# A change to a kernel

A Trainium2 kernel in raw Bass. Each change is traced through the code before it is run; then its result is given, and at the end why.

## The inputs

From the reference program:

~~~python
kernel_name = 'mk_decoder_postln_d1_seqx_r8_cbb2b7'
~~~

The reference program's inputs, by name, type and shape:

~~~text
x: float32 [32, 128, 128]
ctx_1024: float32 [32, 128, 128]
mask_Bx1xSxS2_bk1: bool [32, 1, 128, 128]
L0_attn_w_in: float32 [812, 128]
L0_attn_w_out: float32 [128, 256]
L0_attn_dt_bias: float32 [4]
L0_attn_D: float32 [4]
L0_xattn_Wq: float32 [128, 128]
L0_xattn_bq: float32 [128]
L0_xattn_Wk: float32 [128, 128]
L0_xattn_bk: float32 [128]
L0_xattn_Wv: float32 [128, 128]
L0_xattn_bv: float32 [128]
L0_xattn_Wo: float32 [128, 128]
L0_xattn_bo: float32 [128]
L0_ffn_gate_w: float32 [16, 128]
L0_ffn_gate_bias: float32 [16]
L0_ffn_Wg: float32 [16, 64, 128]
L0_ffn_Wu: float32 [16, 64, 128]
L0_ffn_Wd: float32 [16, 128, 64]
L0_ffn_Ws_g: float32 [128, 128]
L0_ffn_Ws_u: float32 [128, 128]
L0_ffn_Ws_d: float32 [128, 128]
~~~

## The kernel

This version passes the check below. Parts that the changes do not touch are left out, as marked.

~~~python
from contextlib import ExitStack
import concourse.bass as bass
from concourse import mybir
F32 = mybir.dt.float32
F32R = mybir.dt.float32r
BF16 = mybir.dt.bfloat16
U8 = mybir.dt.uint8
ALU = mybir.AluOpType
ACT = mybir.ActivationFunctionType
AX_X = mybir.AxisListType.X
P = 128
NSEQ = 32
GS = 4
NG = NSEQ // GS
GT = GS * P
D_INNER = 256
HEADS = 4
HD = D_INNER // HEADS
ROT = 32
PLAIN = P - ROT
# ... lines 21 to 28 left out
XD = P // XH
# ... lines 30 to 39 left out
class Sem:
    def __init__(self, ctx, nc, name, n=1, by=1):
        self.sem = ctx.enter_context(nc.semaphore(name))
# ... lines 43 to 45 left out
    def at(self, g, k=0):
        return (g * self.n + (2 * self.n + k + 1)) * self.by
class DmaSem:
    def __init__(self, ctx, nc, name, dmas=1):
        self.sem = [ctx.enter_context(nc.semaphore(f"{name}{k}")) for k in range(2)]
# ... lines 51 to 54 left out
    def at(self, g, par):
        return g * (self.step // 2) + self.step * (4 - par) // 2
# ... lines 57 to 68 left out
def bc(ap, shape):
    return ap.to_broadcast(shape)
def residual_dve(dve, g, bank, other, normed, done, passed, res, stats, mv, times=1.0):
    residual_sum(dve, g, bank, other, normed, done, res, times)
    statistics(dve, g, done, passed, res, stats, mv)
def residual_sum(dve, g, bank, other, normed, done, res, times=1.0):
# ... lines 75 to 77 left out
def statistics(dve, g, done, passed, res, stats, mv):
    dve.wait_ge(done.sem, done.at(g, 0))
    for b in range(GS):
        dve.bn_stats(stats[:, b, :], res[:, b, :]).then_inc(done.sem, 1)
    dve.wait_ge(done.sem, done.at(g, GS))
    dve.sem_inc(passed, 1)
    for b in range(GS):
        dve.bn_aggr(mv[:, b, :], stats[:, b, :]).then_inc(done.sem, 1)
def normalise_pool(pool, g, res_ready, done, res, mv, rstd, norm_c, out, out_free=None):
    pool.wait_ge(res_ready.sem, res_ready.at(g, 2 * GS))
    pool.tensor_tensor(rstd[:, :], mv[:, :, 1], norm_c[:, 0, :], ALU.add).then_inc(done.sem, 1)
    pool.tensor_tensor(res[:, :, :], res[:, :, :], bc(mv[:, :, 0:1], [P, GS, P]), ALU.subtract).then_inc(done.sem, 1)
# ... lines 90 to 94 left out
    pool.tensor_tensor(out, res[:, :, :], bc(rstd[:, :, None], [P, GS, P]), ALU.mult).then_inc(done.sem, 1)
# ... lines 96 to 100 left out
def projection_tensors(ctx, nc, t):
    def sb(name, shape, dt=F32):
        return ctx.enter_context(nc.sbuf_tensor(name, shape, dt))
    def sem(name, n=1):
        return Sem(ctx, nc, name, n)
# ... lines 106 to 112 left out
    a.dram = [nc.dram_tensor(n, (2, 2, KEPT, P, 2 * P), BF16, kind="Internal").ap() for n in ("q_scratch", "k_scratch")]
    a.first = sb("q_stack0", [P, 2, XH // 2, 2 * P], BF16), sb("k_stack0", [P, 2, XH // 2, 2 * P], BF16)
    a.ones = ctx.enter_context(nc.semaphore("k_stack0_ones"))
# ... lines 116 to 119 left out
    a.mm = sem("q_mm"), sem("k_mm")
# ... lines 121 to 128 left out
def x1T_hi(act, a, g, bank):
    act.wait_ge(a.p_x.sem, a.p_x.at(g))
    act.wait_ge(a.mm[0].sem, a.mm[0].at(g - 1))
    act.activation(a.xT_hl[:, 0, :], bank[:, :], ACT.Copy).then_inc(a.a_x.sem, 1)
# ... lines 133 to 135 left out
def x1T_lo(dve, a, g, bank):
    dve.wait_ge(a.a_x.sem, a.a_x.at(g))
    dve.tensor_tensor(a.xT_hl[:, 1, :], bank[:, :], a.xT_hl[:, 0, :].bitcast(F32), ALU.subtract).then_inc(a.v_x.sem, 1)
def part_first(act, a, g, par, which, bank):
    act.wait_ge(a.mm[which].sem, a.mm[which].at(g))
    act.wait_ge(a.stored[which].sem[1 - par], a.stored[which].at(g - 1, 1 - par))
    act.activation(a.part[which][:, 0, :], bank[:, :], ACT.Identity, bias=a.bqk[:, which:which + 1]).then_inc(a.act[which].sem, 1)
# ... lines 143 to 156 left out
        mm = pe.transpose(bank[:, b * P:(b + 1) * P], src[:, b, :], t["ident32"][:, :])
# ... lines 158 to 162 left out
        mm = pe.matmul(bank[:, :], a.wqk_hl[:, which, w, :], src[:, v, :], start=(n == 0), stop=(n == 2))
    mm.then_inc(a.mm[which].sem, 1)
def store_parts(sp, a, g, par, which):
# ... lines 166 to 168 left out
    part, rows, done = a.part[which], a.dram[which][par], a.stored[which].sem[par]
    first = 1 - which
    for half in range(2):
        tok = slice(half * 2 * P, half * 2 * P + 2 * P)
        sp.dma_start(rows[half, first:first + 3].rearrange("r p t -> p r t"), part[:, :, tok]).then_inc(done, 16)
    sp.dma_start(rows[:, 3 * which].rearrange("h p t -> p h t"), part[:, 0, :].rearrange("p (h t) -> p h t", h=2)).then_inc(done, 16)
def stack(sp, a, par, half, which, tile):
    rows = a.dram[which][par, half].rearrange("r (e j c) t -> j r e (c t)", e=XD, j=2)
# ... lines 177 to 182 left out
def mixer_output(pe, t, g, bank):
    pe.wait_ge(t["y_gated"].sem, t["y_gated"].at(g, 1))
    pe.wait_ge(t["x1_res"].sem, t["x1_res"].at(g - 1, 0))
    for b in range(GS):
        for k in range(2):
            mm = pe.matmul(bank[:, b * P:(b + 1) * P], t["y"][:, k, b * P:(b + 1) * P], t["w_out"][:, k, :],
                           start=(k == 0), stop=(k == 1))
    mm.then_inc(t["out_mm"].sem, 1)
def mixer(nc, t, d, psum, a):
    with ExitStack() as ctx:
        def sb(name, shape, dt=F32):
            return ctx.enter_context(nc.sbuf_tensor(name, shape, dt))
        def sem(name, n=1, by=1):
            return Sem(ctx, nc, name, n, by)
        ident, ident32, norm_c = t["ident"], t["ident32"], t["norm_c"]
        xT = t["x2"]
# ... lines 199 to 205 left out
        soft = sb("soft", [P, NSEQ, 2 * HEADS])
        gate = sb("gate", [P, NSEQ, HEADS])
        ngate = sb("ngate", [P, NSEQ, HEADS])
        shares = sb("shares", [P, NSEQ, 2, HEADS])
        gamma, beta = shares[:, :, 0, :], shares[:, :, 1, :]
        decay = sb("decay", [P, NSEQ, HEADS])
        alpha = sb("alpha", [P, NSEQ, HEADS])
        upto_s = sb("neg_sums", [P, NSEQ, HEADS])
        sum_rows = sb("sum_rows", [P, P])
        half_dt = sb("half_dt", [P, NSEQ, HEADS])
        th = sb("th", [P, NSEQ, ROT])
        w_loaded, const = sem("w_loaded", 1, 16), sem("const")
        wprep = sem("wprep")
        expo = sb("expo", [P, 2, HEADS, P])
        xhl = sb("xhl", [P, 2, 2, GS, P + 1], F32R)
        turns = sb("turns", [P, GS, HEADS, 2, ROT])
        ang, frac = sb("ang", [P, 2, GT]), sb("frac", [P, 2, GT])
        trig = sb("trig", [P, 2, GT])
        whole = trig
        s_hi, s_lo = sem("x_hi"), sem("x_lo")
        s_coef, s_share, s_alpha = (ctx.enter_context(nc.semaphore(n)) for n in ("exponents_pool", "shares_pool", "alpha_ready"))
        s_turns, s_theta, s_ang = sem("turns_ready", 2), sem("theta_mm", 2), sem("ang_ready", 2)
        s_whole, s_frac, s_trig = sem("whole_ready", 2), sem("frac_ready", 2), sem("trig_ready", 2)
        s_feat = sem("feat_mm", 6)
        s_hiz = sem("feat_act", 4)
        s_prod = sem("feat_dve", 8)
        s_row = [sem(f"row_loaded{b}", 1, 16) for b in range(GS)]
        s_sel = sem("row_causal", GS)
        s_sums, s_summed = (ctx.enter_context(nc.semaphore(n)) for n in ("sums_mm", "sums_copied"))
        s_stored = ctx.enter_context(nc.semaphore("rows_stored"))
        pool_passed = ctx.enter_context(nc.semaphore("mixer_pool_passed"))
# ... lines 237 to 259 stand in the diff
                act.wait_ge(s_frac.sem, s_frac.at(g, k))
                act.wait_ge(s_prod.sem, s_prod.at(g - 1, 3))
                act.activation(trig[:, k, :], frac[:, k, :], ACT.Sin, scale=TWO_PI).then_inc(s_trig.sem, 1)
        def split_hi(act, g, par):
            act.wait_ge(s_y.sem, s_y.at(g - 2, 3))
            act.sem_inc(act_passed, 1)
            act.activation(xhl[:, par, 0, :, 1:], xT[:, bass.ds(g * GS, GS), :], ACT.Copy).then_inc(s_hi.sem, 1)
        def steps_of(pool, g):
            pool.wait_ge(s_theta.sem, s_theta.at(g - 1, 1))
            for cs in range(2):
                pool.tensor_tensor(turns[:, :, :, cs, :],
                                   bc(th[:, bass.ds(g * GS, GS), None, :], [P, GS, HEADS, ROT]),
                                   bc(half_dt[:, bass.ds(g * GS, GS), :, None], [P, GS, HEADS, ROT]),
                                   ALU.mult).then_inc(s_turns.sem, 1)
        def fractions(dve, g):
            dve.wait_ge(s_ang.sem, s_ang.at(g, 1))
            dve.wait_ge(s_prod.sem, s_prod.at(g - 1, 3))
            dve.tensor_scalar(whole[:, :, :], ang[:, :, :], ROUND, -ROUND, ALU.add, ALU.add).then_inc(s_whole.sem, 2)
            dve.wait_ge(s_whole.sem, s_whole.at(g, 1))
            dve.wait_ge(s_trig.sem, s_trig.at(g - 1, 1))
            dve.tensor_tensor(frac[:, :, :], ang[:, :, :], whole[:, :, :], ALU.subtract).then_inc(s_frac.sem, 2)
        def split_lo(dve, g, par):
            dve.wait_ge(s_hi.sem, s_hi.at(g))
# ... lines 283 to 292 stand in the diff
                                   upto[:, :], start=True, stop=True)
# ... lines 294 to 300 stand in the diff
                m = (P, P, PLAIN, PLAIN, P, P)[c]
                w = w_feat[:, :, c, 0:m] if c < 4 else w_z[:, :, (c - 4) * P:(c - 3) * P]
                for n, (i, v) in enumerate(((0, 0), (0, 1), (1, 0))):
                    mm = pe.matmul(bank[0:m, :], w[:, i, :], xhl[:, par, v, :, 1:], start=(n == 0), stop=(n == 2))
                mm.then_inc(s_feat.sem, 1)
        def exponents(pool, half):
            dec = decay[:, HALVES[half], :]
            pool.tensor_tensor(dec, dec, soft[:, HALVES[half], 0:4], ALU.mult).then_inc(s_coef, 1)
        def coefficients(pool, half):
            seqs, dt = HALVES[half], soft[:, HALVES[half], 0:4]
            pool.tensor_tensor(gamma[:, seqs, :], gate[:, seqs, :], dt, ALU.mult).then_inc(s_share, 1)
            pool.wait_ge(s_share, 3 * half + 1)
            pool.tensor_tensor(ngate[:, seqs, :], dt, gamma[:, seqs, :], ALU.subtract).then_inc(s_share, 1)
        def sums(pe, half, bank):
            dec = decay[:, HALVES[half], :].rearrange("p b h -> p (b h)")
            pe.wait_ge(s_coef, half + 1)
            pe.matmul(bank[64 * half:64 * half + 64, 0:P], dec, upto[:, :], start=True, stop=True)
            pe.matmul(bank[:, P:P + 64], upto[:, :], dec, start=True, stop=True).then_inc(s_sums, 1)
        def sums_out(act, half, bank):
            rows_of = slice(64 * half, 64 * half + 64)
            act.wait_ge(s_sums, half + 1)
            act.activation(sum_rows[rows_of, :], bank[rows_of, 0:P], ACT.Copy).then_inc(s_summed, 1)
            act.activation(upto_s[:, HALVES[half], :].rearrange("p b h -> p (b h)"), bank[:, P:P + 64], ACT.Copy, scale=-1.0)\
                .then_inc(s_summed, 1)
        def store_sums(sp, half):
            rows_of = slice(64 * half, 64 * half + 64)
            sp.wait_ge(s_summed, 2 * half + 1)
            sp.dma_start(rows_dram[rows_of, :], sum_rows[rows_of, :]).then_inc(s_stored, 16)
        def load_row(sp, g, b):
            sp.wait_ge(s_exp.sem, s_exp.at(g - 1, HEADS * b + HEADS - 1))
            sp.dma_start(rows[:, b, :, :], rows_dram[bass.ds((g * GS + b) * HEADS, HEADS), :]
                         .rearrange("h t -> (h t)").partition_broadcast(P).rearrange("p (h t) -> p h t", h=HEADS))\
                .then_inc(s_row[b].sem, 16)
        def causal(pool, g, b):
            pool.wait_ge(s_row[b].sem, s_row[b].at(g))
            pool.sem_inc(pool_passed, 1)
            pool.affine_select(out=rows[:, b, :, :], in_=rows[:, b, :, :], compare_op=ALU.is_ge, fill=NEG, base=0,
                               pattern=[[0, HEADS], [1, P]], channel_multiplier=-1).then_inc(s_sel.sem, 1)
        def expos(act, g, b):
            act.wait_ge(s_sel.sem, s_sel.at(g, b))
            act.wait_ge(s_mix.sem, s_mix.at(g, b - 2))
            for h in range(HEADS):
                act.activation(expo[:, b % 2, h, :], rows[:, b, h, :], ACT.Exp,
# ... lines 344 to 347 left out
        def betas(pool, half):
# ... lines 349 to 351 left out
            pool.tensor_tensor(beta[:, seqs, :], ngate[:, seqs, :], alpha[:, seqs, :], ALU.mult).then_inc(s_share, 1)
        with ExitStack() as c1:
# ... lines 354 to 358 left out
            small = c1.enter_context(nc.sbuf_tensor("small", [P, NSEQ, SMALL], F32))
            e8 = c1.enter_context(nc.sbuf_tensor("e8", [P, NSEQ, 2 * HEADS], F32))
            s8 = c1.enter_context(nc.sbuf_tensor("s8", [P, NSEQ, 2 * HEADS], F32))
            q8 = c1.enter_context(nc.sbuf_tensor("q8", [P, NSEQ, 2 * HEADS], F32))
            p8 = c1.enter_context(nc.sbuf_tensor("p8", [P, NSEQ, 2 * HEADS], F32))
            wqk = c1.enter_context(nc.sbuf_tensor("wqk", [P, 2, P], F32))
            s_att = c1.enter_context(nc.semaphore("att_weights"))
            BIASED, DONE = (18, 36), (35, 53)
            s_xt = [c1.enter_context(nc.semaphore(f"xt_loaded{g}")) for g in range(NG)]
            s_mm = c1.enter_context(nc.semaphore("small_mm"))
            s_ev = c1.enter_context(nc.semaphore("small_copied"))
            s_act = c1.enter_context(nc.semaphore("small_act"))
            s_dve = c1.enter_context(nc.semaphore("small_dve"))
            s_pool = c1.enter_context(nc.semaphore("mixer_consts"))
            s_wl = c1.enter_context(nc.semaphore("mixer_weights"))
            s_win = c1.enter_context(nc.semaphore("w_in_loaded"))
            block = c1.enter_context(nc.Block())
            @block.sync
            def _(sp):
                sp.dma_start(w_in[:, :], d["w_inT"]).then_inc(s_win, 16)
                for g in range(NG):
                    sp.dma_start(xT[:, g * GS:(g + 1) * GS, :], d["xT"][:, g * GT:(g + 1) * GT]
# ... lines 381 to 386 left out
                sp.dma_start(a.cin[:, :, :], d["ctxT"][:, 0:2 * GT].rearrange("p (g t) -> p g t", t=GT)).then_inc(s_att, 16)
# ... lines 388 to 396 left out
            def _(pool):
# ... lines 398 to 404 left out
                pool.affine_select(out=upto[:, :], in_=scratch[:, :], compare_op=ALU.is_ge, fill=0.0, base=0,
                                   pattern=[[1, P]], channel_multiplier=-1).then_inc(s_pool, 1)
                pool.affine_select(out=ident[:, :], in_=scratch[:, :], compare_op=ALU.is_equal, fill=0.0, base=0,
                                   pattern=[[1, P]], channel_multiplier=-1).then_inc(s_pool, 1)
                pool.affine_select(out=ident32[:, :], in_=scratch[:, :], compare_op=ALU.is_equal, fill=0.0, base=0,
# ... lines 410 to 416 stand in the diff
                coefficients(pool, 0)
                betas(pool, 0)
                pool.wait_ge(s_dve, DONE[1])
                exponents(pool, 1)
            @block.tensor
            def _(pe):
                for s in (s_theta, s_feat, s_xx, s_g, s_y, s_o):
                    s.prime(pe)
                pe.wait_ge(s_win, 16)
                for g in range(NG):
# ... lines 427 to 429 left out
                    for b in range(GS):
                        mm = pe.matmul(psum[g % 2][:, b * SMALL:(b + 1) * SMALL], xT[:, g * GS + b, :],
                                       w_in[:, O_S:], start=True, stop=True)
                    mm.then_inc(s_mm, 1)
# ... lines 434 to 440 stand in the diff
            @block.scalar
            def _(act):
                for s in (s_hi, s_hiz, s_exp, s_ang, s_trig):
                    s.prime(act)
                act.wait_ge(s_xt[0], 16)
                split_hi(act, 0, 0)
                for half, seqs in enumerate(HALVES):
                    for g in range(half * NG // 2, (half + 1) * NG // 2):
                        act.wait_ge(s_mm, g + 1)
                        act.activation(small[:, g * GS:(g + 1) * GS, :], psum[g % 2][:, 0:GS * SMALL], ACT.Copy).then_inc(s_ev, 1)
# ... lines 451 to 457 left out
                sums_out(act, 0, PX0)
# ... lines 459 to 461 left out
                sums_out(act, 1, PX1)
            @block.vector
            def _(dve):
# ... lines 465 to 469 left out
                for s in (s_lo, s_prod, s_xg, s_mix, s_yg, s_whole, s_frac):
# ... lines 471 to 479 left out
                link(dve.tensor_tensor(w_dx32[:, :].rearrange("p (h e) -> p h e", h=HEADS),
                                       w_in[:, O_X:O_X + D_INNER].rearrange("p (h e) -> p h e", h=HEADS),
                                       bc(d_skip[:, :, None], [P, HEADS, HD]), ALU.mult))
                parts = [(w_feat[:, :, c, :].rearrange("p v (h r) -> p v h r", h=4), bc(w_in[:, None, o:o + ROT], [P, 4, ROT]))
                         for c, o in ((0, O_B), (1, O_C))]
                parts += [(w_feat[:, :, c, 0:PLAIN], w_in[:, o + ROT:o + P]) for c, o in ((2, O_B), (3, O_C))]
# ... lines 486 to 497 left out
                for half, seqs in enumerate(HALVES):
# ... lines 499 to 510 left out
                    link(dve.tensor_scalar(q, p, 1.0 / 13, None, ALU.mult))
                    for k in range(5, 0, -1):
                        link(dve.scalar_tensor_tensor(q, q, 1.0 / (2 * k + 1), p, ALU.add, ALU.mult))
                    link(dve.scalar_tensor_tensor(q, q, 1.0, s, ALU.add, ALU.mult))
                    link(dve.tensor_scalar(p, u, 0.0, None, ALU.max))
                    link(dve.scalar_tensor_tensor(u, q, 2.0, p, ALU.mult, ALU.add))
                    link(dve.tensor_scalar(half_dt[:, seqs, :], soft[:, seqs, 0:4], 0.5, None, ALU.mult))
                    link(dve.tensor_scalar(decay[:, seqs, :], soft[:, seqs, 4:8], -1.0, -A_FLOOR, ALU.mult, ALU.min))
                    assert steps[0] == DONE[half], steps
                fractions(dve, 0)
        xres = sb("xres0", [P, GS, P]), t["xres1"]
        b_rot = sb("b_rot", [P, 2, 2, GT])
        plain = sb("plain", [PLAIN, 2, 2, 2, GT], F32R)
        tz = sb("tz", [P, 2, 2, GT])
        mix = sb("mix", [P, 2, HEADS, P])
# ... lines 526 to 528 left out
        res, stats, mv, rstd = t["res"], t["stats"], t["mv"], t["rstd"]
        x1 = t["x1"]
        s_res, s_x1 = t["x1_res"], t["x1_out"]
        block = ctx.enter_context(nc.Block())
        @block.sync
        def _(sp):
# ... lines 535 to 537 left out
            for g in range(2):
                sp.dma_start(a.mask8[:, g, :].bitcast(mybir.dt.int32), d["mask"][:, g * GT:(g + 1) * GT])\
                    .then_inc(a.d_mask.sem[g], 16)
            sp.wait_ge(s_stored, 32)
            def group(g, par, left):
                sp.wait_ge(s_res.sem, s_res.at(g - 2, 0))
                sp.dma_start(xres[par][:, :, :], d["x"].rearrange("(b t) d -> t b d", t=P)[:, bass.ds(g * GS, GS), :])\
# ... lines 545 to 556 left out
            pairs(sp, group)
        @block.scalar
        def _(act):
            for s in (a.a_c, a.a_x, *a.act):
                s.prime(act)
# ... lines 562 to 568 stand in the diff
                    act.wait_ge(s_feat.sem, s_feat.at(g, 4 + k))
                    act.wait_ge(s_yg.sem, s_yg.at(g - 1, k))
                    act.activation(tz[:, 0, k, :], (P0, P1)[k][:, :], ACT.Tanh, scale=0.5).then_inc(s_hiz.sem, 1)
            def group(g, par, left):
                if left:
                    split_hi(act, g + 1, 1 - par)
                for b in range(GS):
# ... lines 576 to 581 left out
                    if not left and b == 0:
                        x1T_hi(act, a, 0, P0)
                        part_first(act, a, 0, 0, 1, P1)
                    if not left and b == 1:
                        part_second(act, a, 0, 1)
                        context_hi(act, a, 1, 1)
                        part_first(act, a, 0, 0, 0, P0)
                    if not left and b == 2:
                        part_second(act, a, 0, 0)
                        part_first(act, a, 1, 1, 1, P1)
                    if not left and b == 3:
                        part_second(act, a, 1, 1)
                        x1T_hi(act, a, 1, P0)
# ... lines 595 to 608 left out
        def _(pool):
            for s in (s_x1, *a.third):
# ... lines 611 to 615 left out
            def normalise(g):
                normalise_pool(pool, g, s_res, s_x1, res, mv, rstd, norm_c, x1[:, bass.ds(g * GS, GS), :])
            def group(g, par, left):
# ... lines 619 to 627 left out
                if left:
# ... lines 629 to 633 left out
                    if left == 2:
                        pool.wait_ge(s_frac.sem, s_frac.at(g + 2, 1))
# ... lines 636 to 647 left out
            for b in range(2):
                inputs_of(0, b)
            pairs(pool, group)
        @block.vector
        def _(dve):
# ... lines 653 to 667 stand in the diff
                    dve.tensor_tensor(plain[:, par, k, 1, :], (P0, P1)[k][0:PLAIN, :], plain[:, par, k, 0, :].bitcast(F32),
                                      ALU.subtract).then_inc(s_prod.sem, 1)
            def gates(g):
                for k in range(2):
                    dve.wait_ge(s_hiz.sem, s_hiz.at(g, 2 + k))
                    dve.wait_ge(s_yg.sem, s_yg.at(g - 1, k))
                    dve.scalar_tensor_tensor(tz[:, 1, k, :], tz[:, 0, k, :], 1.0, (P0, P1)[k][:, :], ALU.add, ALU.mult)\
                        .then_inc(s_prod.sem, 1)
            def inputs_of(g, b):
                dve.wait_ge(s_xx.sem, s_xx.at(g, b))
                dve.wait_ge(s_w.sem, s_w.at(g, b - 2))
                dve.tensor_tensor(xg[:, b % 2, :, :].rearrange("p s (h e) -> p (s h) e", h=HEADS),
                                  (PX0, PX1)[b % 2][:, :].rearrange("p (s h e) -> p (s h) e", s=2, h=HEADS),
                                  bc(shares[:, bass.ds(g * GS + b, 1), :, :].rearrange("p o s h -> p (o s h)")[:, :, None],
                                     [P, 2 * HEADS, HD]), ALU.mult).then_inc(s_xg.sem, 1)
            def group(g, par, left):
                if left:
                    split_lo(dve, g + 1, 1 - par)
# ... lines 686 to 696 stand in the diff
                        x1T_lo(dve, a, 0, P0)
                        part_rest(dve, a, 0, 1, P1)
                    if not left and b == 1:
                        context_lo(dve, a, 1, 1)
                        part_rest(dve, a, 0, 0, P0)
                    if not left and b == 3:
                        part_rest(dve, a, 1, 1, P1)
                        x1T_lo(dve, a, 1, P0)
# ... lines 705 to 710 left out
                dve.wait_ge(s_prod.sem, s_prod.at(g, 7))
                for k in range(2):
                    dve.scalar_tensor_tensor(y[:, k, :], tz[:, 1, k, :], 0.5, (PY0, PY1)[k][:, :], ALU.mult, ALU.mult)\
                        .then_inc(s_yg.sem, 1)
                if left:
                    gates(g + 1)
                    inputs_of(g + 1, 0)
                    if left == 1:
# ... lines 719 to 726 stand in the diff
            dve.wait_ge(s_share, 6)
            inputs_of(0, 0)
            pairs(dve, group)
        @block.tensor
        def _(pe):
            for s in (a.p_x, *a.mm):
                s.prime(pe)
            def tokens(g, par, b):
                bank = (PX0, PX1)[b % 2]
                pe.wait_ge(s_xg.sem, s_xg.at(g, b - 2))
                for shift in range(2):
                    for n, (a, v) in enumerate(((0, 0), (0, 1), (1, 0))):
                        mm = pe.matmul(bank[:, shift * D_INNER:(shift + 1) * D_INNER], xhl[:, par, a, b, 1 - shift:P + 1 - shift],
                                       w_x[:, v, :], start=(n == 0), stop=(n == 2))
                mm.then_inc(s_xx.sem, 1)
            def scores(g, par, b):
# ... lines 743 to 754 stand in the diff
            def skip(g, par):
                for k in range(2):
                    pe.wait_ge(s_yg.sem, s_yg.at(g - 1, k))
                    for n, (a, v) in enumerate(((0, 0), (0, 1), (1, 0))):
                        pe.matmul((PY0, PY1)[k][:, :], w_dx[:, a, k * P:(k + 1) * P], xhl[:, par, v, :, 1:],
                                  start=(n == 0), stop=False, skip_group_check=True)
            def back(g, b):
                pe.wait_ge(s_mix.sem, s_mix.at(g, b))
                pe.wait_ge(s_w.sem, s_w.at(g, b))
                for h in range(HEADS):
                    mm = pe.matmul((PY0, PY1)[h // 2][64 * (h % 2):64 * (h % 2) + 64, b * P:(b + 1) * P],
                                   w_tok[:, b % 2, h * HD:(h + 1) * HD], mix[:, b % 2, h, :],
                                   start=False, stop=True, skip_group_check=True)
                mm.then_inc(s_y.sem, 1)
            def group(g, par, left):
                if left:
                    theta(pe, g + 1)
                skip(g, par)
# ... lines 773 to 784 stand in the diff
                        project(pe, a, 0, 0, P0)
                    if not left and b == 2:
                        pe.wait_ge(a.dve[1].sem, a.dve[1].at(0))
                        project(pe, a, 1, 1, P1)
                if not left:
                    pe.wait_ge(a.dve[0].sem, a.dve[0].at(0))
                    transpose_x1(pe, a, t, x1[:, GS:2 * GS, :], P0)
# ... lines 792 to 794 left out
                if left:
                    tokens(g + 1, 1 - par, 0)
                if not left:
                    pe.wait_ge(a.dve[1].sem, a.dve[1].at(1))
# ... lines 799 to 805 stand in the diff
            pairs(pe, group)
def attention(nc, t, d, psum, a, e):
    NROW = NP * XD
    UNITS = 4
    DIAG = P + XD
    with ExitStack() as ctx:
        def sb(name, shape, dt=F32):
            return ctx.enter_context(nc.sbuf_tensor(name, shape, dt))
        def sem(name, n=1, by=1):
            return Sem(ctx, nc, name, n, by)
        def raw(name):
            return ctx.enter_context(nc.semaphore(name))
# ... lines 818 to 829 left out
        nmT = sb("nmT", [48, GT], BF16)
# ... lines 831 to 834 left out
        res, stats, mv, rstd = t["res"], t["stats"], t["mv"], t["rstd"]
        x1, x2, ident, ident32, norm_c = (t[k] for k in ("x1", "x2", "ident", "ident32", "norm_c"))
# ... lines 837 to 853 left out
        sp_passed, act_passed, dve_passed, pe_passed = raw("att_sp_passed"), raw("att_act_passed"), raw("att_dve_passed"), raw("att_pe_passed")
        pool_passed = raw("att_pool_passed")
        TT0, TT1, SS0, SS1, U0, U1, PF, PO = psum
# ... lines 857 to 861 left out
        def _(sp):
            def loads(g, par):
                sp.wait_ge(p_v.sem, p_v.at(g - 2))
                sp.dma_start(cin[:, par, :], d["ctxT"][:, bass.ds(g * GT, GT)]).then_inc(d_c.sem[par], 16)
# ... lines 866 to 967 left out
        def _(act):
# ... lines 969 to 976 left out
            def store_max(g, par, half):
                act.wait_ge(p_mt.sem, p_mt.at(g, half))
                act.wait_ge(d_ms[half].sem[1 - par], d_ms[half].at(g - 1, 1 - par))
                tok = slice(half * 2 * P, half * 2 * P + 2 * P)
                act.activation(nmT[:, tok], PO[:, :].bitcast(BF16)[0:48, tok], ACT.Copy).then_inc(a_mt.sem, 1)
# ... lines 982 to 984 left out
                act.dma_start(m_dram[par, half], nmT[:, tok]).then_inc(d_ms[half].sem[par], 16)
# ... lines 986 to 1044 left out
        def _(dve):
# ... lines 1046 to 1086 left out
            def norm(g):
# ... lines 1088 to 1090 left out
                dve.tensor_tensor(flat, flat, U1[:, :], ALU.mult).then_inc(v_norm.sem, 1)
# ... lines 1092 to 1158 left out
        def _(pe):
# ... lines 1160 to 1182 left out
            def masked(banks, par, b, kind):
                for ver in range(2):
                    for j in range(2):
                        rows, half = slice(64 * j, 64 * j + 64), (j + ver) % 2
# ... lines 1187 to 1189 left out
            def products(banks, left_stack, right_stack, k, par, b, p, done):
                half, tok = b // 2, slice(b % 2 * P, b % 2 * P + P)
                for i in range(4):
                    for j in range(2):
                        row, c0 = unit_rows(2 * j + p)
# ... lines 1195 to 1198 left out
            def scores(g, par, b, p):
                pe.wait_ge(v_max.sem, v_max.at(g, 4 * b + 2 * p - 1))
                masked((SS0, SS1), par, b, 2)
                products((SS0, SS1), q_stack, k_stack, NROW, par, b, p, p_s)
# ... lines 1203 to 1214 left out
            def weigh(g, par, b, k):
# ... lines 1216 to 1223 left out
                for i in range(4):
                    for u in range(UNITS):
                        if k:
                            mm = pe.matmul(U1[32 * u:32 * u + 32, 0:P], ones_s[:, 4 * b + i, :, :].rearrange("p r c -> p (r c)"),
                                           prob[:, b % 2, u, i, :], start=(b == 0 and i == 0), stop=(b == GS - 1 and i == 3),
                                           skip_group_check=True)
# ... lines 1230 to 1242 left out
            def max_rows(g, half, freed):
                pe.wait_ge(v_split.sem, v_split.at(g, 4 * half + 3))
                pe.wait_ge(*freed)
# ... lines 1246 to 1326 left out
def expert_tensors(ctx, nc, t, psum, a):
    def sb(name, shape, dt=F32):
        return ctx.enter_context(nc.sbuf_tensor(name, shape, dt))
    def sem(name, n=1):
        return Sem(ctx, nc, name, n)
# ... lines 1332 to 1340 left out
    e.before = sb("before", [P, 4, 4])
# ... lines 1342 to 1354 left out
    e.loaded, e.steps, e.dve_passed = (ctx.enter_context(nc.semaphore(n)) for n in
# ... lines 1356 to 1362 left out
    before, steps = e.before, e.steps
# ... lines 1364 to 1412 left out
def expert_scores(dve, e, g):
    dve.wait_ge(e.a_l.sem, e.a_l.at(g))
    dve.wait_ge(e.v_sel.sem, e.v_sel.at(g - 1, 11))
    dve.tensor_scalar(e.score[:, :, :], e.th16[:, :, :], 0.5, 0.5, ALU.mult, ALU.add).then_inc(e.v_sc.sem, 1)
# ... lines 1417 to 1442 left out
def select_experts(dve, e, g):
# ... lines 1444 to 1450 left out
    dve.sem_inc(e.dve_passed, 1)
# ... lines 1452 to 1455 left out
    dve.sem_inc(e.dve_passed, 1)
# ... lines 1457 to 1475 left out
        mm = pe.transpose(e.PF[:, b * P:(b + 1) * P], src[:, b, :], e.ident32[:, :])
# ... lines 1477 to 1480 left out
        mm = pe.matmul(e.PF[:, b * EXPERTS:(b + 1) * EXPERTS], e.xT32[:, b * P:(b + 1) * P], e.wg_raw[:, :], start=True, stop=True)
# ... lines 1482 to 1486 left out
        mm = pe.transpose(e.PF[0:32, b * P:(b + 1) * P],
                          e.cw_hl[:, b, :, :].rearrange("p v e -> p (v e)").bitcast(F32), e.ident32[:, :])
    mm.then_inc(e.p_c.sem, 1)
def experts(nc, t, d, out, psum, e):
    with ExitStack() as ctx:
        def sb(name, shape, dt=F32):
            return ctx.enter_context(nc.sbuf_tensor(name, shape, dt))
        def sem(name, n=1, by=1):
            return Sem(ctx, nc, name, n, by)
        def raw(name):
            return ctx.enter_context(nc.semaphore(name))
# ... lines 1498 to 1503 left out
        res, stats, mv, rstd = t["res"], t["stats"], t["mv"], t["rstd"]
        normed = sb("normed", [P, 2, GS, P])
        x2, ident32, norm_c = t["x2"], t["ident32"], t["norm_c"]
# ... lines 1507 to 1511 left out
        dve_passed = e.dve_passed
        GG, UU, WW, PF, PO = psum[0:2], psum[2:4], psum[4:6], psum[6], psum[7]
        block = ctx.enter_context(nc.Block())
        @block.sync
        def _(sp):
# ... lines 1517 to 1519 left out
            def load(g, par):
                sp.wait_ge(p_x.sem, p_x.at(g - 2))
                sp.dma_start(xs[:, par, :, :], x2[:, bass.ds(g * GS, GS), :]).then_inc(d_x.sem[par], 16)
# ... lines 1523 to 1565 left out
        def _(dve):
            for s in (v_gu, v_hid, v_res):
                s.prime(dve)
            def hidden(g, par, c):
# ... lines 1570 to 1576 left out
                dve.tensor_tensor(dst, sg[:, k, :], UU[k][:, :], ALU.mult).then_inc(v_gu.sem, 1)
                if c:
                    dve.wait_ge(v_gu.sem, v_gu.at(g, c))
                    dve.wait_ge(p_w.sem, p_w.at(g, c - 1))
                    dve.tensor_tensor(hid[:, c, :], gu[:, k, :], WW[(c - 1) % 2][:, :], ALU.mult).then_inc(v_hid.sem, 1)
# ... lines 1582 to 1605 left out
        def _(pe):
# ... lines 1607 to 1612 left out
            def up(g, par, c):
                k = (par + c) % 2
                for which, bank, freed, done in ((0, GG[k], a_s, p_g), (1, UU[k], v_gu, p_u)):
                    pe.wait_ge(freed.sem, freed.at(g, c - 2))
                    for n, (a, v) in enumerate(((0, 0), (0, 1), (1, 0))):
                        mm = pe.matmul(bank[:, :], w_up[:, which, a, c, :], xT_hl[par][:, v, :], start=(n == 0), stop=(n == 2))
# ... lines 1619 to 1624 left out
            def down(g, c):
# ... lines 1626 to 1630 left out
                for b in range(GS):
                    mm = pe.matmul(PO[:, b * P:(b + 1) * P], hid[:, c, b * P:(b + 1) * P], w_down[:, c, :],
                                   start=(c == 0 and b == 0), stop=(c == NC - 1), skip_group_check=True)
# ... lines 1634 to 1647 left out
                if left:
                    up(*nxt, 1)
                down(g, NC - 1)
            up(0, 0, 0)
            up(0, 0, 1)
# ... lines 1653 to 1660 stand in the diff
            t[name] = ctx.enter_context(nc.sbuf_tensor(name, [P, P], F32))
        a = projection_tensors(ctx, nc, t)
        t["w_out"] = ctx.enter_context(nc.sbuf_tensor("w_out", [P, 2, P], F32))
        t["y"] = ctx.enter_context(nc.sbuf_tensor("y", [P, 2, GT], F32))
        t["xres1"] = ctx.enter_context(nc.sbuf_tensor("xres1", [P, GS, P], F32))
        t["y_gated"], t["out_mm"], t["x_in"] = Sem(ctx, nc, "y_gated", 2), Sem(ctx, nc, "out_mm"), DmaSem(ctx, nc, "x_in")
        for name, shape in (("res", [P, GS, P]), ("stats", [P, GS, 6]), ("mv", [P, GS, 2]), ("rstd", [P, GS])):
            t[name] = ctx.enter_context(nc.sbuf_tensor(name, shape, F32))
        for x in ("x1", "x2"):
            t[x + "_res"], t[x + "_out"] = Sem(ctx, nc, x + "_sum_ready", 1 + 2 * GS), Sem(ctx, nc, x + "_ready", 4)
        t["norm_c"] = ctx.enter_context(nc.sbuf_tensor("norm_c", [P, 2, GS], F32))
        mixer(nc, t, d, psum, a)
        e = expert_tensors(ctx, nc, t, psum, a)
        attention(nc, t, d, psum, a, e)
        experts(nc, t, d, out, psum, e)
# ... lines 1676 to 1682 left out
def lay_out(inputs):
# ... lines 1684 to 1688 left out
    m = np.asarray(a["mask"]).reshape(NSEQ, P, P)
    kinds = (m, np.roll(m, P // 2, 1), m.swapaxes(1, 2), np.roll(m.swapaxes(1, 2), P // 2, 1))
    a["mask"] = np.ascontiguousarray(np.stack(kinds).transpose(2, 1, 0, 3)).reshape(P, NSEQ * KINDS * P).view(np.int32)
# ... lines 1692 to 1699 left out
def kernel(**inputs):
# ... lines 1701 to 1705 left out
    out = nc.dram_tensor("out", (NSEQ * P, P), F32, kind="ExternalOutput").ap()
    build(nc, d, out)
    r = run_bass_kernel_spmd(nc, [{k + "_in": a for k, a in arrays.items()}], core_ids=[0])
    return r.results[0]["out"].reshape(NSEQ, P, P)
~~~

## The check

Each version is built for the chip and then run in the instruction-level simulator with its race detector on. The run must end, and the outputs must be finite and agree with the reference within bounds. A version can fail by a data race, a semaphore race, a deadlock, NaN or inf, wrong values, a read of memory that it has not written, or a refusal by the build. The simulator fills memory that was never written with NaN and refuses most reads of bytes that still belong to an earlier tile.

## Change 1, to the kernel above

~~~diff
--- before.py
+++ after.py
@@ -237,23 +237,23 @@
         rows_dram = nc.dram_tensor("sum_rows_scratch", (NSEQ * HEADS, P), F32, kind="Internal").ap()
         rows = sb("rows", [P, GS, HEADS, P])
         s_xx = sem("x_mm", GS)
-        s_g = sem("g_mm", GS)
+        s_g = sem("g_mm", 2 * GS)
         s_exp = sem("expo_ready", GS * HEADS)
         s_xg, s_w = sem("xg_ready", GS), sem("w_ready", GS)
         s_mix = sem("mix_ready", GS)
         s_y = sem("y_mm", GS)
         s_yg, s_o, s_x = t["y_gated"], t["out_mm"], t["x_in"]
-        c_rot = sb("c_rot", [P, 2, 2, 2, GT])
+        c_rot = sb("c_rot", [P, 2, 2, GT])
         s_zero = ctx.enter_context(nc.semaphore("x_zero_columns"))
-        s_off = ctx.enter_context(nc.semaphore("c_rot_zeroed"))
         act_passed = ctx.enter_context(nc.semaphore("mixer_act_passed"))
         dve_passed = ctx.enter_context(nc.semaphore("mixer_dve_passed"))
-        P0, P1, PX0, PX1, PG, PY0, PY1, PO = psum
+        P0, P1, PX0, PX1, GA, GB, PY0, PY1 = psum
+        pair = t["pair"]
         HALVES = (slice(0, NSEQ // 2), slice(NSEQ // 2, NSEQ))
         def angles(act, g):
-            for k in range(2):
-                act.wait_ge(s_theta.sem, s_theta.at(g, k))
-                act.wait_ge(s_frac.sem, s_frac.at(g - 1, k))
+            for n, k in enumerate((1, 0)):
+                act.wait_ge(s_theta.sem, s_theta.at(g, n))
+                act.wait_ge(s_frac.sem, s_frac.at(g - 1, 1))
                 act.activation(ang[:, k, :], (P0, P1)[k][:, :], ACT.Identity, bias=phase[:, 0:1]).then_inc(s_ang.sem, 1)
         def sines(act, g):
             for k in range(2):
@@ -283,10 +283,12 @@
             dve.tensor_tensor(xhl[:, par, 1, :, 1:], xT[:, bass.ds(g * GS, GS), :], xhl[:, par, 0, :, 1:].bitcast(F32),
                               ALU.subtract)\
                 .then_inc(s_lo.sem, 1)
-        def theta(pe, g):
+        def theta(pe, g, output_in_P0=True):
             pe.wait_ge(s_turns.sem, s_turns.at(g, 1))
-            for k in range(2):
-                pe.wait_ge(s_prod.sem, s_prod.at(g - 1, 6 + k))
+            pe.wait_ge(s_prod.sem, s_prod.at(g - 1, 7))
+            for k in (1, 0):
+                if k == 0 and output_in_P0:
+                    pe.wait_ge(s_res.sem, s_res.at(g - 2, 0))
                 for b in range(GS):
                     mm = pe.matmul((P0, P1)[k][:, b * P:(b + 1) * P],
                                    turns[:, b, 2 * k:2 * k + 2, :, :].rearrange("p h c r -> p (h c r)"),
@@ -294,7 +296,7 @@
                 mm.then_inc(s_theta.sem, 1)
         def features(pe, g, par, cs):
             pe.wait_ge(s_lo.sem, s_lo.at(g))
-            freed = [(s_ang, 0), (s_ang, 1), (s_prod, 1), (s_prod, 3), (s_prod, 4), (s_prod, 5)]
+            freed = [(s_ang, 1), (s_ang, 1), (s_prod, 1), (s_prod, 3), (s_prod, 4), (s_prod, 5)]
             for c in cs:
                 bank = (P0, P1)[c % 2]
                 pe.wait_ge(freed[c][0].sem, freed[c][0].at(g, freed[c][1]))
@@ -410,7 +412,6 @@
                                    pattern=[[1, P]], channel_multiplier=-1).then_inc(s_pool, 1)
                 for k, value in enumerate((LN_EPS, -0.5)):
                     pool.memset(norm_c[:, k, :], value).then_inc(s_pool, 1)
-                pool.memset(c_rot[:, :, :, :, :], 0.0).then_inc(s_off, 1)
                 pool.wait_ge(s_dve, DONE[0])
                 exponents(pool, 0)
                 steps_of(pool, 0)
@@ -434,7 +435,7 @@
                 pe.wait_ge(s_ev, NG)
                 pe.wait_ge(s_pool, 2)
                 sums(pe, 0, PX0)
-                theta(pe, 0)
+                theta(pe, 0, False)
                 pe.wait_ge(s_zero, 1)
                 features(pe, 0, 0, (0, 1))
                 sums(pe, 1, PX1)
@@ -562,7 +563,7 @@
             def plain_hi(g, par):
                 for k in range(2):
                     act.wait_ge(s_feat.sem, s_feat.at(g, 2 + k))
-                    act.wait_ge(s_g.sem, s_g.at(g - 2, GS - 1))
+                    act.wait_ge(s_g.sem, s_g.at(g - 2, 2 * GS - 1))
                     act.activation(plain[:, par, k, 0, :], (P0, P1)[k][0:PLAIN, :], ACT.Copy).then_inc(s_hiz.sem, 1)
             def gates(g):
                 for k in range(2):
@@ -653,15 +654,12 @@
             for s in (s_res, a.v_c, a.v_x, *a.dve):
                 s.prime(dve)
             def rotate(g, par):
-                dve.wait_ge(s_g.sem, s_g.at(g - 2, GS - 1))
+                dve.wait_ge(s_g.sem, s_g.at(g - 2, 2 * GS - 1))
                 dve.wait_ge(s_feat.sem, s_feat.at(g, 0))
                 dve.wait_ge(s_trig.sem, s_trig.at(g, 1))
                 dve.tensor_tensor(b_rot[:, par, :, :], bc(P0[:, None, :], [P, 2, GT]), trig[:, :, :], ALU.mult).then_inc(s_prod.sem, 2)
                 dve.wait_ge(s_feat.sem, s_feat.at(g, 1))
-                for j in range(2):
-                    half = slice(64 * j, 64 * j + 64)
-                    dve.tensor_tensor(c_rot[half, par, :, j, :], bc(P1[half, None, :], [64, 2, GT]), trig[half, :, :], ALU.mult)\
-                        .then_inc(s_prod.sem, 1)
+                dve.tensor_tensor(c_rot[:, par, :, :], bc(P1[:, None, :], [P, 2, GT]), trig[:, :, :], ALU.mult).then_inc(s_prod.sem, 2)
             def plain_lo(g, par):
                 for k in range(2):
                     dve.wait_ge(s_hiz.sem, s_hiz.at(g, k))
@@ -686,11 +684,12 @@
                 for b in range(GS):
                     if b:
                         inputs_of(g, b)
-                    dve.wait_ge(s_g.sem, s_g.at(g, b))
+                    dve.wait_ge(s_g.sem, s_g.at(g, 2 * b + 1))
                     dve.wait_ge(s_exp.sem, s_exp.at(g, HEADS * b + HEADS - 1))
                     dve.wait_ge(s_y.sem, s_y.at(g, b - 2))
-                    dve.tensor_tensor(mix[:, b % 2, :, :], PG[:, :].rearrange("p (h t) -> p h t", h=HEADS),
-                                      expo[:, b % 2, :, :], ALU.mult).then_inc(s_mix.sem, 1)
+                    dve.tensor_tensor(mix[:, b % 2, :, :].rearrange("p (k j) t -> p j k t", j=2),
+                                      pair[:, :, 0:2 * P].rearrange("p j (k t) -> p j k t", k=2),
+                                      expo[:, b % 2, :, :].rearrange("p (k j) t -> p j k t", j=2), ALU.mult).then_inc(s_mix.sem, 1)
                     if left and b == 0:
                         fractions(dve, g + 1)
                     if not left and b == 0:
@@ -719,8 +718,7 @@
                         context_lo(dve, a, 0, 0)
                     dve.wait_ge(s_o.sem, s_o.at(g))
                     dve.wait_ge(s_x.sem[par], s_x.at(g, par))
-                    residual_dve(dve, g, PO, xres[par][:, :, :], s_x1, s_res, dve_passed, res, stats, mv)
-            dve.wait_ge(s_off, 1)
+                    residual_dve(dve, g, P0, xres[par][:, :, :], s_x1, s_res, dve_passed, res, stats, mv)
             rotate(0, 0)
             plain_lo(0, 0)
             gates(0)
@@ -743,12 +741,16 @@
                 pe.wait_ge(s_mix.sem, s_mix.at(g, b - 1))
                 tok = slice(b * P, (b + 1) * P)
                 for n, (a, v) in enumerate(((0, 0), (0, 1), (1, 0))):
-                    pe.matmul(PG[:, :], plain[:, par, 0, a, tok], bc(plain[:, par, 1, v, None, tok], [PLAIN, HEADS, P]),
-                              start=(n == 0), stop=False, skip_group_check=True)
+                    for bank in (GA, GB):
+                        pe.matmul(bank[:, 0:2 * P], plain[:, par, 0, a, tok], bc(plain[:, par, 1, v, None, tok], [PLAIN, 2, P]),
+                                  start=(n == 0), stop=False, skip_group_check=True)
                 for k in range(2):
-                    mm = pe.matmul(PG[:, 2 * k * P:(2 * k + 2) * P], b_rot[:, par, k, tok], c_rot[:, par, k, :, tok],
-                                   start=False, stop=True, skip_group_check=True)
-                mm.then_inc(s_g.sem, 1)
+                    for j, bank in enumerate((GA, GB)):
+                        rows = slice(64 * j, 64 * j + 64)
+                        mm = pe.matmul(bank[:, k * P:(k + 1) * P], b_rot[rows, par, k, tok], c_rot[rows, par, k, tok],
+                                       start=False, stop=True, skip_group_check=True)
+                        if k:
+                            mm.then_inc(s_g.sem, 1)
             def first_scores(g, par):
                 pe.wait_ge(s_prod.sem, s_prod.at(g, 5))
                 scores(g, par, 0)
@@ -773,12 +775,13 @@
                 if not left:
                     pe.wait_ge(s_prod.sem, s_prod.at(g, 7))
                     pe.wait_ge(s_x1.sem, s_x1.at(0, 3))
+                    pe.wait_ge(s_res.sem, s_res.at(g - 1, 0))
                     transpose_x1(pe, a, t, x1[:, 0:GS, :], P0)
                     project(pe, a, 0, 1, P1)
                 for b in range(1, GS):
                     tokens(g, par, b)
+                    scores(g, par, b)
                     back(g, b - 1)
-                    scores(g, par, b)
                     if left and b < 3:
                         features(pe, g + 1, 1 - par, (2 * b - 2, 2 * b - 1))
                     if not left and b == 1:
@@ -799,7 +802,8 @@
                     project(pe, a, 1, 0, P1)
                 if left:
                     first_scores(g + 1, 1 - par)
-                    mixer_output(pe, t, g, PO)
+                    pe.wait_ge(s_prod.sem, s_prod.at(g + 1, 6))
+                    mixer_output(pe, t, g, P0)
             features(pe, 0, 0, range(2, 6))
             tokens(0, 0, 0)
             first_scores(0, 0)
@@ -1653,8 +1657,13 @@
             pairs(pe, group)
 def build(nc, d, out):
     with ExitStack() as ctx:
-        psum = [ctx.enter_context(nc.psum_tensor(f"bank{k}", [P, 512], F32)) for k in range(8)]
-        t = {k: ctx.enter_context(nc.sbuf_tensor(k, [P, NSEQ, P], F32)) for k in ("x1", "x2")}
+        t = {}
+        low = [ctx.enter_context(nc.psum_tensor(f"bank{k}", [P, 512], F32)) for k in range(4)]
+        t["pair"] = ctx.enter_context(nc.psum_tensor("bank_pair", [P, 2, 512], F32))
+        psum = [*low, *(t["pair"][:, j, :] for j in range(2)),
+                *(ctx.enter_context(nc.psum_tensor(f"bank{k}", [P, 512], F32)) for k in range(6, 8))]
+        for k in ("x1", "x2"):
+            t[k] = ctx.enter_context(nc.sbuf_tensor(k, [P, NSEQ, P], F32))
         t["ident"] = ctx.enter_context(nc.sbuf_tensor("ident", [P, P], BF16))
         t["ident32"] = ctx.enter_context(nc.sbuf_tensor("ident32", [P, P], F32))
         for name in ("w_v", "w_o", "b_v", "b_o"):
~~~

### Trace

1. Hunks in order.
 - Mixer declarations: `s_g` goes from GS to 2*GS slots, `c_rot` loses an axis, `s_off` goes, banks 4 to 7 become GA, GB, PY0, PY1, and `pair` appears.
 - `angles`: order 1, 0, waiting on `s_theta.at(g, n)` and `s_frac.at(g-1, 1)`.
 - `theta`: order 1, 0, one wait on `s_prod` 7, and a wait on `s_res.at(g-2, 0)` before P0.
 - `features`: c=0 waits on ang slot 1.
 - First block: the memset of `c_rot` is gone; `theta(pe, 0, False)`.
 - `plain_hi`, `rotate`: `s_g` index 2*GS-1; `c_rot` is written by one op that adds 2.
 - DVE group: mix waits on 2*b+1 and reads `pair`; the residual reads P0; the `s_off` wait is gone.
 - `scores`: plain products into GA and GB, rotary products by 64-row halves, two increments.
 - PE group: an `s_res` wait before `transpose_x1`, scores before back, and `mixer_output` into P0 after `s_prod.at(g+1, 6)`.
 - `build`: four single banks, one two-bank tensor, two single banks.

2. PSUM space and names. Four banks, [P, 2, 512] fp32 = 4096 bytes = two banks, and two more give exactly 8. `pair[:, j, :]` starts at a bank boundary, so GA and GB are whole banks. `psum[4]` and `psum[5]` are now access patterns rather than handles. The printed users, GA and GB in `scores`, `U1[:, :]`, `U1[32*u:...]` and `WW[...][:, :]`, only slice them. Other users are left out. Banks 6 and 7 stay handles, so `PO[:, :].bitcast(BF16)` is untouched.

3. Head layout. Head h = 2k+j. The theta stationary is `h c r` over heads 2k and 2k+1, so partitions 64j..64j+63 belong to head 2k+j. The old `c_rot` put zeros in the other half; a K=64 product gives the same sum. For k=1, j=0 the product lands in GA columns 128:256, head 2. The mix reads `pair` as j, k, t with steps 512, 128, 1, and views `mix` and `expo` through `(k j) t -> p j k t`, steps 128, 256, 1. For (j=0, k=1) that is `mix` head 2. The layouts agree.

4. Is the mix operand legal? It has three free dims, one PSUM input and one SBUF input. The Trainium skill's PSUM page limits VectorE to one PSUM tensor input, which holds, and its advanced page lets one instruction read several banks. The three-dimensional form fits the DVE tensor_tensor layout.

5. Accumulation bits. In each bank n=0 has `start=True`, M=128, covering four quadrants and columns 0:256. Later products do not start, so they add on set bits. GA and GB are separate zero regions, so the second start does not clear the first. No group shares them.

6. Row tiles. Rows 0:64 write only GA and rows 64:128 only GB, so the two concurrent row tiles never meet in one bank. The plain products before them have K=96 and overlap both halves in the array (rows 64:96 for the second), so they are not a disjoint tile running beside them. Operand starts 0 and 64 are legal. `b_rot` and `c_rot` take the same rows.

7. `s_g` counts. Each b adds one on (k=1, j=0) and one on (k=1, j=1): 8 per group. The base is 8g+16. For g=0, b=0 the mix waits for 18, both increments. For b=3 it waits for 24. `rotate` at g=0 waits on `at(-2, 7)` = 8, below the primed 16 that the `at` formula supposes; at g=2 it waits for 24, the last product of group 0. Matmuls complete in program order, so k=0 products are covered too. Every printed user was changed.

8. `s_prod` counts. b_rot 2, c_rot 2, plain_lo 2, gates 2: eight. `at(g,3)` now comes from one op that covers both halves, so no wait can pass on half of it. `c_rot` is wholly written before `first_scores` waits on slot 5, so nothing reads the bytes that the memset used to fill, and both sides of `s_off` are removed.

9. Theta and angles. theta(g) increments after P1 and then after P0. `angles` takes n=0 with k=1, n=1 with k=0: matching. ang is overwritten after `s_frac.at(g-1, 1)`, the whole subtraction. Features c=0 into P0 needs the second angle read, slot 1; c=1 waits for the same. `fractions` waits on slot 1. All close.

10. P0 as output bank. What stood in P0 before `mixer_output(g)`? z features c=4 of g+1, read by ACT tanh and then by DVE gates k=0. Slot 6 counts seven, the gate k=0 increment, and that op itself waited on `s_hiz`. So both readers are done. After the output the next PE write into P0 is theta(g+2), k=0, which waits on `s_res.at(g, 0)`, the residual sum of g. Its k=1 write into P1 waits on `s_prod.at(g+1, 7)`. For g=0, theta(1) waits on `at(-1, 0)` = -9+18+1 = 10, within the priming that DVE does in the second block. theta(0) skips the wait, since `s_res` is not yet primed there.

11. Last group g=7: no theta. `transpose_x1` writes P0 after the added wait `s_res.at(6, 0)`, so the output of group 6 has been read. The last output itself is made in the attention code, which is left out.

12. Does the new PE dependence close a cycle? In group g, PE theta(g+1) waits for residual(g-1). DVE issues that before anything of group g, needing `s_o(g-1)`, already issued, x loaded, and a `res` buffer freed by pool normalise(g-2). Pool group g-2 has a wait on `s_frac.at(g, 1)` in view. fractions(g) is in DVE group g-1 after mix 0, and needs theta(g), issued in PE group g-1. The whole round, from theta(g+1) to theta(g), goes back a group, so the chain ends. The hidden pool lines cannot be followed further.

13. Does `s_prod.at(g+1, 6)` hang? DVE order is y(g), gates(g+1), inputs_of, then the wait on `s_o(g)`. gates(g+1) needs tanh, which needs feature 4 of g+1. The call with c=4, 5 is among hidden lines 792 to 794 or nearby, before this place as the loop stops at c=3. Nothing in gates needs the output of g, so no cycle shows.

14. Reordered loop, b=1: tokens(1), scores(1) waiting on mix(0), back(0). Mix(0) needs `s_y.at(g, -2)`, a previous-group slot. b=3: scores(3) waits on mix(2), which needs `s_y(0)`, from back(0) at b=1. DVE inputs_of(3) needs tokens(3), issued before scores(3). back(2) follows and mix(3) needs `s_y(1)`, from b=2. No wait looks forward. GA and GB are rewritten only after mix(b-1) has read both.

15. Weighing. No fault was found. The riskiest new access is `mixer_output(pe, t, g, P0)`, closed before by `s_prod.at(g + 1, 6)` and after by `pe.wait_ge(s_res.sem, s_res.at(g - 2, 0))` in `theta`. What remains is hidden use of banks 4 and 5 as handles, and hidden pool or ACT order. The forecast is a pass.

Verdict before the run: it passes the check (chance of passing: 86 in 100).

### Result

The version passed the check. It also gave the right result on a Trainium2 chip.

## Why change 1 passed

A near version failed with a data race:

~~~text
PsumBankConflict: PSUM bank conflict (core 0): PE WRITE(bank_pair) and the earlier DVE READ(bank_pair) both use PSUM bank 4, partitions 0-31, and nothing orders them: the earlier instruction is DVE instruction #71 and engine PE is only synchronized with DVE instructions through #68.
Prior Instruction I-1505 : DVE TensorTensor wait:S[y_mm]>=R[DVE_tmp_1502] out=[dt.float32@mix_set:[[1024, 128], [128, 2], [256, 2], [1, 128]]] in=[dt.float32@bank_pair_set:[[1024, 128], [512, 2], [1, 256]], dt.float32@expo_set:[[1024, 128], [128, 2], [256, 2], [1, 128]]] op=AluOpType.mult  update:S[mix_ready]++1
[cut]
~~~

From that version to this one:

~~~diff
--- before.py
+++ after.py
@@ -689,5 +689,5 @@
                     dve.wait_ge(s_y.sem, s_y.at(g, b - 2))
                     dve.tensor_tensor(mix[:, b % 2, :, :].rearrange("p (k j) t -> p j k t", j=2),
-                                      pair[:, :, b % 2 * 2 * P:(b % 2 + 1) * 2 * P].rearrange("p j (k t) -> p j k t", k=2),
+                                      pair[:, :, 0:2 * P].rearrange("p j (k t) -> p j k t", k=2),
                                       expo[:, b % 2, :, :].rearrange("p (k j) t -> p j k t", j=2), ALU.mult).then_inc(s_mix.sem, 1)
                     if left and b == 0:
@@ -739,14 +739,14 @@
                 mm.then_inc(s_xx.sem, 1)
             def scores(g, par, b):
-                pe.wait_ge(s_mix.sem, s_mix.at(g, b - 2))
-                tok, c0 = slice(b * P, (b + 1) * P), b % 2 * 2 * P
+                pe.wait_ge(s_mix.sem, s_mix.at(g, b - 1))
+                tok = slice(b * P, (b + 1) * P)
                 for n, (a, v) in enumerate(((0, 0), (0, 1), (1, 0))):
                     for bank in (GA, GB):
-                        pe.matmul(bank[:, c0:c0 + 2 * P], plain[:, par, 0, a, tok], bc(plain[:, par, 1, v, None, tok], [PLAIN, 2, P]),
+                        pe.matmul(bank[:, 0:2 * P], plain[:, par, 0, a, tok], bc(plain[:, par, 1, v, None, tok], [PLAIN, 2, P]),
                                   start=(n == 0), stop=False, skip_group_check=True)
                 for k in range(2):
                     for j, bank in enumerate((GA, GB)):
                         rows = slice(64 * j, 64 * j + 64)
-                        mm = pe.matmul(bank[:, c0 + k * P:c0 + (k + 1) * P], b_rot[rows, par, k, tok], c_rot[rows, par, k, tok],
+                        mm = pe.matmul(bank[:, k * P:(k + 1) * P], b_rot[rows, par, k, tok], c_rot[rows, par, k, tok],
                                        start=False, stop=True, skip_group_check=True)
                         if k:
~~~

The riskiest place is the reuse of banks GA and GB from one `b` to the next. `scores` writes columns `0:2 * P` of both while DVE reads the same columns of `pair` for `mix`. PE is kept off by `pe.wait_ge(s_mix.sem, s_mix.at(g, b - 1))`: the multiply that read both banks has completed before the next product starts. For `b` = 0 the wait falls on the last mix of the group before.

The near version waited only for `s_mix.at(g, b - 2)` and alternated column halves with `c0 = b % 2 * 2 * P`. The bytes were disjoint but the banks were not. Its message names a PE write and an earlier DVE read, both in bank 4, partitions 0-31. PE is synchronized with DVE only through #68, and the read is #71. That read is the `mult` from `bank_pair` that increments `mix_ready`. The deciding rule is in the message and in the Trainium skill's PSUM page: two engines must be ordered by bank and quadrant, not by address. The skill measured disjoint columns of one bank colliding on trn2. The near version on a chip: not run.

The trace in hindsight. The forecast was right. Step 14 decided it: "GA and GB are rewritten only after mix(b-1) has read both". The near version lacks exactly that order. Step 15 ranked the P0 reuse as riskiest; step 10 closes it with printed waits, and its counts 7 and 10 recount, as do 18, 24 and 8 in step 7.



Step 11 placed the last output in left-out attention code. Step 12 could not follow the hidden Pool lines. Step 13 guessed where features 4 and 5 are issued. Step 2 left hidden uses of banks 4 and 5 open. The pass shows that this build accepts those uses and that no deadlock occurs in the run. The right result on the chip also supports the paired-bank read and the 64-row products in steps 4 and 6.

To carry over. When a change moves a PSUM result that PE writes and DVE reads into shared or alternating column ranges, check that PE's wait covers the last read of the whole bank and quadrant; disjoint columns give no protection.
